# Filler matmuls in the expert step loop of the token stage, to keep TensorE busy

A Trainium2 kernel in raw Bass, reviewed for correctness before it was run.

## The reference

~~~python
import numpy as np
import jax
import jax.numpy as jnp
def _softmax(x, axis=-1):
    return jax.nn.softmax(x, axis=axis)
def _gelu(x):
    return jax.nn.gelu(x, approximate=True)
def _silu(x):
    return jax.nn.silu(x)
def _sigmoid(x):
    return jax.nn.sigmoid(x)
def _layernorm(x, axis=-1, eps=1e-05):
    m = jnp.mean(x, axis=axis, keepdims=True)
    v = jnp.var(x, axis=axis, keepdims=True)
    return (x - m) / jnp.sqrt(v + eps)
def _scatter_add(tgt, idx, src, axis=0):
    return tgt.at[idx].add(src)
def _segment_sum(src, seg, n):
    return jax.ops.segment_sum(src, seg, n)
kernel_name = 'mk_conv_attn_hybrid_d2_conv_nhwc256_r4_64897f'
def setup_inputs(seed: int=0):
    np.random.seed(seed)
    _w = jnp.asarray
    def _rec_inputs():
        import jax
        import jax.numpy as jnp
        _gk = jax.random.key(seed)
        x = 7.22e-05 + 1 * jax.random.normal(jax.random.fold_in(_gk, 1), (8, 16, 16, 64), jnp.float32)
        return x
    x = _rec_inputs()
    def _L0_conv_setup():
        import jax, jax.numpy as jnp
        import numpy as np
        N, H, W, C = (8, 16, 16, 64)
        GC = 8
        G = C // GC
        K = 3
        KK = K * K
        DK = 3
        def _dcnv4(x, dw_w, dw_b, om_w, om_b, vp_w, vp_b, op_w):
            n, h, w, c = x.shape
            xdw = jax.lax.conv_general_dilated(x, dw_w, window_strides=(1, 1), padding='SAME', dimension_numbers=('NHWC', 'HWIO', 'NHWC'), feature_group_count=c) + dw_b
            om = (xdw @ om_w + om_b).reshape(n, h, w, G, KK * 3)
            offset = om[..., :2 * KK].reshape(n, h, w, G, KK, 2)
            mask = om[..., 2 * KK:]
            value = (x @ vp_w + vp_b).reshape(n, h, w, G, GC)
            kg = (jnp.arange(K) - (K - 1) // 2).astype(jnp.float32)
            ky = jnp.repeat(kg, K)
            kx = jnp.tile(kg, K)
            base_y = jnp.arange(h, dtype=jnp.float32).reshape(1, h, 1, 1, 1)
            base_x = jnp.arange(w, dtype=jnp.float32).reshape(1, 1, w, 1, 1)
            py = base_y + ky + offset[..., 1]
            px = base_x + kx + offset[..., 0]
            y0 = jnp.floor(py)
            x0 = jnp.floor(px)
            ty = py - y0
            tx = px - x0
            n_idx = jnp.arange(n).reshape(n, 1, 1, 1, 1)
            g_idx = jnp.arange(G).reshape(1, 1, 1, G, 1)
            def gather(yi, xi):
                valid = (yi >= 0) & (yi <= h - 1) & (xi >= 0) & (xi <= w - 1)
                yc = jnp.clip(yi, 0, h - 1).astype(jnp.int32)
                xc = jnp.clip(xi, 0, w - 1).astype(jnp.int32)
                v = value[n_idx, yc, xc, g_idx]
                return v * valid[..., None].astype(value.dtype)
            v00 = gather(y0, x0)
            v01 = gather(y0, x0 + 1)
            v10 = gather(y0 + 1, x0)
            v11 = gather(y0 + 1, x0 + 1)
            sampled = ((1 - ty) * (1 - tx))[..., None] * v00 + ((1 - ty) * tx)[..., None] * v01 + (ty * (1 - tx))[..., None] * v10 + (ty * tx)[..., None] * v11
            out = jnp.einsum('nhwgkc,nhwgk->nhwgc', sampled, mask).reshape(n, h, w, c)
            return out @ op_w
        key = jax.random.key(seed)
        ks = jax.random.split(key, 6)
        s = 0.02
        return {'x': jax.random.normal(ks[0], (N, H, W, C), jnp.float32), 'dw_w': jax.random.normal(ks[1], (DK, DK, 1, C), jnp.float32) * s, 'dw_b': jnp.zeros((C,), jnp.float32), 'om_w': jax.random.normal(ks[2], (C, G * KK * 3), jnp.float32) * s, 'om_b': jnp.zeros((G * KK * 3,), jnp.float32), 'vp_w': jax.random.normal(ks[3], (C, C), jnp.float32) * s, 'vp_b': jnp.zeros((C,), jnp.float32), 'op_w': jax.random.normal(ks[4], (C, C), jnp.float32) * s}
    _L0_conv_all = _L0_conv_setup()
    _L0_conv_in = {k: v for k, v in _L0_conv_all.items() if k in ('dw_w', 'dw_b', 'om_w', 'om_b', 'vp_w', 'vp_b', 'op_w')}
    del _L0_conv_all
    def _L1_attn_setup():
        import jax, jax.numpy as jnp
        import numpy as np
        B, N, F = (4, 1024, 64)
        key = jax.random.key(seed)
        ks = jax.random.split(key, 7)
        s = 1.0 / np.sqrt(F)
        return {'x': jax.random.normal(ks[0], (B, N, F), dtype=jnp.float32), 'Wq': jax.random.normal(ks[1], (F, F), dtype=jnp.float32) * s, 'bq': jnp.zeros((F,), dtype=jnp.float32), 'Wk': jax.random.normal(ks[2], (F, F), dtype=jnp.float32) * s, 'bk': jnp.zeros((F,), dtype=jnp.float32), 'Wv': jax.random.normal(ks[3], (F, F), dtype=jnp.float32) * s, 'bv': jnp.zeros((F,), dtype=jnp.float32)}
    _L1_attn_all = _L1_attn_setup()
    _L1_attn_in = {k: v for k, v in _L1_attn_all.items() if k in ('Wq', 'bq', 'Wk', 'bk', 'Wv', 'bv')}
    del _L1_attn_all
    def _L1_ffn_setup():
        import jax, jax.numpy as jnp
        import numpy as np
        D_MODEL = 64
        N_EXPERTS = 16
        HIDDEN = 128
        SCALE = 0.02
        key = jax.random.key(seed)
        ks = jax.random.split(key, 5)
        x = jax.random.normal(ks[0], (4, 2048, D_MODEL), dtype=jnp.float32)
        gate_w = jax.random.normal(ks[1], (D_MODEL, N_EXPERTS), dtype=jnp.float32) * SCALE
        gate_b = jnp.zeros((N_EXPERTS,), dtype=jnp.float32)
        w1 = jax.random.normal(ks[2], (N_EXPERTS, D_MODEL, HIDDEN), dtype=jnp.float32) * SCALE
        w2 = jax.random.normal(ks[3], (N_EXPERTS, D_MODEL, HIDDEN), dtype=jnp.float32) * SCALE
        w3 = jax.random.normal(ks[4], (N_EXPERTS, HIDDEN, D_MODEL), dtype=jnp.float32) * SCALE
        return {'x': x, 'gate_w': gate_w, 'gate_b': gate_b, 'w1': w1, 'w2': w2, 'w3': w3}
    _L1_ffn_all = _L1_ffn_setup()
    _L1_ffn_in = {k: v for k, v in _L1_ffn_all.items() if k in ('gate_w', 'gate_b', 'w1', 'w2', 'w3')}
    del _L1_ffn_all
    return {'x': x, 'L0_conv_dw_w': _L0_conv_in['dw_w'], 'L0_conv_dw_b': _L0_conv_in['dw_b'], 'L0_conv_om_w': _L0_conv_in['om_w'], 'L0_conv_om_b': _L0_conv_in['om_b'], 'L0_conv_vp_w': _L0_conv_in['vp_w'], 'L0_conv_vp_b': _L0_conv_in['vp_b'], 'L0_conv_op_w': _L0_conv_in['op_w'], 'L1_attn_Wq': _L1_attn_in['Wq'], 'L1_attn_bq': _L1_attn_in['bq'], 'L1_attn_Wk': _L1_attn_in['Wk'], 'L1_attn_bk': _L1_attn_in['bk'], 'L1_attn_Wv': _L1_attn_in['Wv'], 'L1_attn_bv': _L1_attn_in['bv'], 'L1_ffn_gate_w': _L1_ffn_in['gate_w'], 'L1_ffn_gate_b': _L1_ffn_in['gate_b'], 'L1_ffn_w1': _L1_ffn_in['w1'], 'L1_ffn_w2': _L1_ffn_in['w2'], 'L1_ffn_w3': _L1_ffn_in['w3']}
def reference(x, L0_conv_dw_w, L0_conv_dw_b, L0_conv_om_w, L0_conv_om_b, L0_conv_vp_w, L0_conv_vp_b, L0_conv_op_w, L1_attn_Wq, L1_attn_bq, L1_attn_Wk, L1_attn_bk, L1_attn_Wv, L1_attn_bv, L1_ffn_gate_w, L1_ffn_gate_b, L1_ffn_w1, L1_ffn_w2, L1_ffn_w3):
    import jax
    import jax.numpy as jnp
    def _L0_conv_ref(x, dw_w, dw_b, om_w, om_b, vp_w, vp_b, op_w):
        import jax, jax.numpy as jnp
        import numpy as np
        N, H, W, C = (8, 16, 16, 64)
        GC = 8
        G = C // GC
        K = 3
        KK = K * K
        DK = 3
        def _dcnv4(x, dw_w, dw_b, om_w, om_b, vp_w, vp_b, op_w):
            n, h, w, c = x.shape
            xdw = jax.lax.conv_general_dilated(x, dw_w, window_strides=(1, 1), padding='SAME', dimension_numbers=('NHWC', 'HWIO', 'NHWC'), feature_group_count=c) + dw_b
            om = (xdw @ om_w + om_b).reshape(n, h, w, G, KK * 3)
            offset = om[..., :2 * KK].reshape(n, h, w, G, KK, 2)
            mask = om[..., 2 * KK:]
            value = (x @ vp_w + vp_b).reshape(n, h, w, G, GC)
            kg = (jnp.arange(K) - (K - 1) // 2).astype(jnp.float32)
            ky = jnp.repeat(kg, K)
            kx = jnp.tile(kg, K)
            base_y = jnp.arange(h, dtype=jnp.float32).reshape(1, h, 1, 1, 1)
            base_x = jnp.arange(w, dtype=jnp.float32).reshape(1, 1, w, 1, 1)
            py = base_y + ky + offset[..., 1]
            px = base_x + kx + offset[..., 0]
            y0 = jnp.floor(py)
            x0 = jnp.floor(px)
            ty = py - y0
            tx = px - x0
            n_idx = jnp.arange(n).reshape(n, 1, 1, 1, 1)
            g_idx = jnp.arange(G).reshape(1, 1, 1, G, 1)
            def gather(yi, xi):
                valid = (yi >= 0) & (yi <= h - 1) & (xi >= 0) & (xi <= w - 1)
                yc = jnp.clip(yi, 0, h - 1).astype(jnp.int32)
                xc = jnp.clip(xi, 0, w - 1).astype(jnp.int32)
                v = value[n_idx, yc, xc, g_idx]
                return v * valid[..., None].astype(value.dtype)
            v00 = gather(y0, x0)
            v01 = gather(y0, x0 + 1)
            v10 = gather(y0 + 1, x0)
            v11 = gather(y0 + 1, x0 + 1)
            sampled = ((1 - ty) * (1 - tx))[..., None] * v00 + ((1 - ty) * tx)[..., None] * v01 + (ty * (1 - tx))[..., None] * v10 + (ty * tx)[..., None] * v11
            out = jnp.einsum('nhwgkc,nhwgk->nhwgc', sampled, mask).reshape(n, h, w, c)
            return out @ op_w
        return _dcnv4(x, dw_w, dw_b, om_w, om_b, vp_w, vp_b, op_w)
    def _L1_attn_ref(x, Wq, bq, Wk, bk, Wv, bv):
        import jax, jax.numpy as jnp
        import numpy as np
        B, N, F = (4, 1024, 64)
        q = jnp.einsum('bnf,gf->bng', x, Wq) + bq
        k = jnp.einsum('bnf,gf->bng', x, Wk) + bk
        v = jnp.einsum('bnf,gf->bng', x, Wv) + bv
        scale = jnp.sqrt(jnp.asarray(F, dtype=jnp.float32))
        scores = jnp.einsum('bnd,bmd->bnm', q, k) / scale
        weights = jax.nn.softmax(scores, axis=-1)
        return jnp.einsum('bnm,bmd->bnd', weights, v)
    def _L1_ffn_ref(x, gate_w, gate_b, w1, w2, w3):
        import jax, jax.numpy as jnp
        import numpy as np
        D_MODEL = 64
        N_EXPERTS = 16
        HIDDEN = 128
        SCALE = 0.02
        n_experts = w1.shape[0]
        logits = jnp.einsum('bsd,de->bse', x, gate_w) + gate_b
        probs = jax.nn.softmax(logits, axis=-1)
        top_probs, top_idx = jax.lax.top_k(probs, 2)
        top_probs = top_probs / jnp.sum(top_probs, axis=-1, keepdims=True)
        dispatch = jnp.sum(jax.nn.one_hot(top_idx, n_experts, dtype=x.dtype) * top_probs[..., None], axis=-2)
        h1 = jnp.einsum('bsd,edh->bseh', x, w1)
        h2 = jnp.einsum('bsd,edh->bseh', x, w2)
        hidden = jax.nn.silu(h1) * h2
        expert_out = jnp.einsum('bseh,eho->bseo', hidden, w3)
        return jnp.einsum('bseo,bse->bso', expert_out, dispatch)
    def _gn(v, G=32, eps=1e-05):
        B_, H_, W_, C_ = v.shape
        g = v.reshape(B_, H_, W_, G, C_ // G)
        m = jnp.mean(g, axis=(1, 2, 4), keepdims=True)
        s = jnp.var(g, axis=(1, 2, 4), keepdims=True)
        return ((g - m) / jnp.sqrt(s + eps)).reshape(v.shape)
    def _ln_c(v, eps=1e-06):
        m = jnp.mean(v, axis=-1, keepdims=True)
        s = jnp.var(v, axis=-1, keepdims=True)
        return (v - m) / jnp.sqrt(s + eps)
    def _ln_t(v, eps=1e-05):
        m = jnp.mean(v, axis=-1, keepdims=True)
        s = jnp.var(v, axis=-1, keepdims=True)
        return (v - m) / jnp.sqrt(s + eps)
    def _to_tokens(v):
        B_, H_, W_, C_ = v.shape
        return v.reshape(B_, H_ * W_, C_)
    def _from_tokens(t, like):
        return t.reshape(like.shape)
    x = x + _L0_conv_ref(_gn(x), L0_conv_dw_w, L0_conv_dw_b, L0_conv_om_w, L0_conv_om_b, L0_conv_vp_w, L0_conv_vp_b, L0_conv_op_w)
    t = _to_tokens(x)
    t = t + _L1_attn_ref(_ln_t(t), L1_attn_Wq, L1_attn_bq, L1_attn_Wk, L1_attn_bk, L1_attn_Wv, L1_attn_bv)
    t = t + _L1_ffn_ref(_ln_t(t), L1_ffn_gate_w, L1_ffn_gate_b, L1_ffn_w1, L1_ffn_w2, L1_ffn_w3)
    x = _from_tokens(t, x)
    return x
_drawn_inputs = setup_inputs
def setup_inputs(seed=0):
    import zlib
    import numpy as np
    out = dict(_drawn_inputs(seed))
    spreads = {'L0_conv_dw_b': (0.0, 0.8),
     'L0_conv_om_b': (0.0, 0.8),
     'L0_conv_vp_b': (0.0, 0.8),
     'L1_attn_bq': (0.0, 0.538),
     'L1_attn_bk': (0.0, 0.8),
     'L1_attn_bv': (0.0, 0.1),
     'L1_ffn_gate_b': (0.0, 0.8)}
    factors = {'L0_conv_dw_w': 8.0,
     'L0_conv_om_w': 8.0,
     'L0_conv_vp_w': 8.0,
     'L0_conv_op_w': 7.552,
     'L1_ffn_gate_w': 8.0,
     'L1_ffn_w1': 8.0,
     'L1_ffn_w2': 8.0,
     'L1_ffn_w3': 8.0}
    for name, (base, spread) in spreads.items():
        noise = np.random.default_rng([zlib.crc32(name.encode()), seed]).standard_normal(out[name].shape)
        drawn = base * np.exp(spread * noise) if base else spread * noise
        out[name] = jnp.asarray(drawn.astype(out[name].dtype))
    for name, factor in factors.items():
        out[name] = (out[name] * factor).astype(out[name].dtype)
    return out
~~~

## The kernel before

This version passed the check below.

Parts that the change does not touch are left out, as marked.

~~~python
from contextlib import ExitStack
import concourse.bass as bass
from concourse import mybir
F32 = mybir.dt.float32
F32R = mybir.dt.float32r
BF16 = mybir.dt.bfloat16
I32 = mybir.dt.int32
U32 = mybir.dt.uint32
ALU = mybir.AluOpType
ACT = mybir.ActivationFunctionType
AX_X = mybir.AxisListType.X
P = 128
IMAGES, H, W, C = 8, 16, 16, 64
PIX = H * W
TT = IMAGES * PIX // P
TPI = PIX // P
GROUPS = 8
GC = C // GROUPS
TAPS = 9
OFFSETS = 2 * TAPS
OMJ = 3 * TAPS
DUO = 2
DUOS = GROUPS // DUO
QUADS = 4
SLABS = IMAGES // 2
SELS = 9
ROWS = 120
BANK = 512
PAIRS = (TAPS + 1) // 2
BATCHES = TAPS
WPI = 2 * BATCHES
TRING, PROD, LAG = 3, 4, 1
EXPERTS, HIDDEN = 16, 128
SCALE = float(C) ** -0.5
GN_EPS, LN_EPS = 1e-5, 1e-5
COUPLES = IMAGES // 2
CAP = IMAGES * PIX
DEAD = EXPERTS * CAP
ROW = C + 2
STEPS = (2 * CAP - EXPERTS) // P + EXPERTS
BLANK = 16 * ROW
BLANKS = 9
# ... lines 43 to 49 left out
KEEP = {"pair": P, "fold": 2 * 32, "rows": DUO, "vp_w": 2 * C, "vp_bias": 2 * DUO * GC, "op_w": C, "dw": TAPS,
        "dw_bias": 1, "om_b": QUADS, "kernel_at": QUADS}
START = {"om_w": QUADS * P, "sel": SELS * P, "grid": QUADS * PIX}
KEEP_COLS, START_COLS = sum(KEEP.values()), sum(START.values())
# ... lines 54 to 59 left out
def conv_stage(nc, d, t_tok, pack, pack_in, slots, blank_in):
    with ExitStack() as ctx:
        def sb(name, shape, dt=F32, where=ctx):
            return where.enter_context(nc.sbuf_tensor(name, shape, dt))
        def sem(name):
            return ctx.enter_context(nc.semaphore(name))
# ... lines 66 to 110 left out
        ps_t = [ctx.enter_context(nc.psum_tensor(f"ps_t{i}", [P, 2, BANK], F32)) for i in range(TRING)]
        ps_d = ctx.enter_context(nc.psum_tensor("ps_d", [P, BANK], F32))
        ps_m = ctx.enter_context(nc.psum_tensor("ps_m", [P, BANK], F32))
# ... lines 114 to 152 left out
        Y, X, M = 0, 1, 2
        REPS = [(Y, 0), (M, 0), (Y, 1), (M, 1), (X, 0), (Y, 2), (M, 2), (Y, 3), (M, 3), (Y, 4), (M, 4),
                (X, 1), (X, 2), (X, 3)]
        JOBS = [("om", 0), ("om", 1), ("v", 0)] + [("rep", r) for r in range(len(REPS))]
        JOBS.insert(2 * LAG + 1, ("out", 0))
        RESIDUAL_AT = 2 * LAG + 1
        TAPS_AT = (4, 5, 7, 8, 10, 11, 13, 14, 16)
        XV_AT = 6
        FIRST = [(Y, 0), (M, 0), (X, 0), (Y, 1), (M, 1), (X, 1), (Y, 2),
                 (M, 2), (X, 2), (Y, 3), (M, 3), (X, 3), (M, 4), (Y, 4)]
        BY_ACT = [job for job in FIRST if job[0] == Y or job == (X, 3)]
        BY_DVE = [job for job in FIRST if job not in BY_ACT]
        TURNED = 2
        FIRST_B = PAIRS - TURNED
# ... lines 167 to 540 left out
                    if positive(4 * s):
                        dve.wait_ge(om_ps, 4 * s)
                if positive(TAPS * s + tap):
                    dve.wait_ge(taps_done, TAPS * s + tap)
                src = xpad[:, s, tap // 3:tap // 3 + H, tap % 3:tap % 3 + W]
                if tap == 0:
                    dve.tensor_scalar(conv[:, :, :], src, dw[:, 0:1], dw_bias[:, 0:1],
                                      ALU.mult, ALU.add).then_inc(taps_done, 1)
                else:
                    dve.scalar_tensor_tensor(out=conv[:, :, :], in0=src, scalar=dw[:, tap:tap + 1],
                                             in1=conv[:, :, :], op0=ALU.mult, op1=ALU.add)\
                       .then_inc(taps_done, 1)
            def v_out(slab):
                dve.wait_ge(v_ps, slab + 1)
                if positive(2 * slab):
                    dve.wait_ge(vt_ready, 2 * slab)
                dve.tensor_tensor(v_sb[:, :, :, :, :].rearrange("p y h j c -> p y (h j c)"),
                                  ps_m[:, :].rearrange("p (y c) -> p y c", y=H),
                                  spread(vp_bias, 1, H), ALU.add).then_inc(v_done, 1)
            def weight(w, i, par):
                dve.wait_ge(sampled, WPI * i + w + 1)
                v, h = divmod(w, 2)
                if w % 4 < 2:
                    dve.wait_ge(a_filled[v // 2][h], 16 * 2 * (i + 1))
                if positive(BATCHES * i + (w - PROD) // 2 + 1):
                    dve.wait_ge(reduced, BATCHES * i + (w - PROD) // 2 + 1)
                t, p = ps_t[w % TRING], product(w, par)
                ms = slice(2 * h, 2 * h + 2)
                if v < BATCHES - 1:
                    dve.tensor_tensor(p[:, :, :], t[:, :, :],
                                      a_rep[par][:, ms, pair_taps(v // 2), :].rearrange("p m t x -> p m (t x)"),
                                      ALU.mult).then_inc(weighted, 1)
                else:
                    dve.tensor_tensor(p[:, :, :].rearrange("p m (h x) -> p m h x", h=2),
                                      t[:, :, :].rearrange("p m (h x) -> p m h x", h=2),
                                      spread(a_rep[par][:, ms, TAPS - 1, :], 2, 2), ALU.mult).then_inc(weighted, 1)
            def residual(i):
                if isinstance(i, int) and i == 0:
                    dve.wait_ge(tokens_in, 16)
                dve.wait_ge(out_ps, i + 1)
                t = t_tok[:, bass.ds(TPI * i, TPI), :].rearrange("p t c -> p (t c)")
                dve.tensor_tensor(t, ps_m[:, 0:TPI * C], t, ALU.add).then_inc(t_done, 1)
            def image(i, par, slab, at_slab, made):
                for w in range(WPI):
                    weight(w, i, par)
                    if par and made and w == 2:
                        v_out(at_slab)
                    if w == RESIDUAL_AT and not (isinstance(i, int) and i == 0):
                        residual(i - 1)
                    if slab is not None and w in TAPS_AT:
                        tap_step(TAPS_AT.index(w), slab)
            for tap in range(TAPS):
                tap_step(tap, 0)
            v_out(0)
            def first_out_mask(k):
                dve.wait_ge(rep_ps, FIRST.index((M, k)) + 1)
                if k > 1:
                    dve.wait_ge(a_done, k - 1)
                wide = 2 if k < PAIRS - 1 else 1
                sign = -1.0 if k < TURNED else 1.0
                dve.tensor_scalar(mask[k % 2][:, 0:wide, :].rearrange("p t x -> p (t x)"),
                                  first_bank(FIRST.index((M, k)))[:, 0:wide * PIX], sign, None, ALU.mult)\
                   .then_inc(first_out, 1)
            def first_abs(k):
                dve.wait_ge(rep_ps, FIRST.index((X, k)) + 1)
                dve.tensor_scalar(b[0][:, pair_taps(k), :].rearrange("p t x -> p (t x)").bitcast(I32),
                                  first_bank(FIRST.index((X, k))).bitcast(I32), 0x7FFFFFFF, None, ALU.bitwise_and)\
                   .then_inc(first_out, 1)
            def first_turn(k):
                dve.wait_ge(first_out, BY_DVE.index((X, k)) + 1)
                v = b[0][:, pair_taps(k), :]
                dve.tensor_scalar(v, v, 1.0, 1.0, ALU.min, ALU.subtract).then_inc(first_hat, 1)
            for k in range(PAIRS):
                first_out_mask(k)
                if (X, k) in BY_DVE:
                    first_abs(k)
                if k < TURNED:
                    first_turn(k)
            image(0, 0, 1, None, True)
            image(1, 1, None, 1, True)
            with dve.Fori(1, IMAGES // 2 - 1) as it:
                image(2 * it, 0, it + 1, None, True)
                image(2 * it + 1, 1, None, it + 1, True)
            image(IMAGES - 2, 0, None, None, True)
            image(IMAGES - 1, 1, None, None, False)
            residual(IMAGES - 1)
        @block.gpsimd
        def _(pool):
            pool.memset(minus_half[:, :], -0.5).then_inc(zeroed, 1)
            pool.memset(xpad[:, :, :, :], 0.0).then_inc(zeroed, 1)
            pool.memset(blank[:, :], 1.0).then_inc(blanked, 1)
            pool.wait_ge(zeroed, 2)
            pool.wait_ge(gn_steps, 5)
            pool.tensor_tensor(grstd[:, :], gvar_eps[:, :], minus_half[:, :], ALU.pow).then_inc(gn_pow, 1)
            def low_offsets(half, n):
                if half == 0 and positive(n):
                    pool.wait_ge(a_done, PAIRS * n)
                pool.wait_ge(om_high, 2 * n + half + 1)
                q = slice(2 * half, 2 * half + 2)
                pool.tensor_tensor(om_r[64:ROWS, q, :], om_f[64:ROWS, q, :], om_r[64:ROWS, q, :].bitcast(F32),
                                   ALU.subtract).then_inc(om_low, 1)
            def tables(n, par, slab):
                pool.wait_ge(keep_in, 16)
                pool.wait_ge(om_low, 2 * n + 2)
                pool.wait_ge(v_done, slab + 1)
                if positive(WPI * (n - 1)):
                    pool.wait_ge(sampled, WPI * (n - 1))
                for j in range(DUO):
                    op = pool.tensor_tensor(vt[par][:, :, j, :, :].rearrange("p h y c -> p y h c"),
                                            v_sb[:, :, par, j, :].rearrange("p y (h c) -> p y h c", h=2),
                                            spread(spread(spread(rows[:, j], 1, H), 2, 2), 3, 4), ALU.mult)
                op.then_inc(vt_ready, 1)
            def masked(k, n, par):
                pool.wait_ge(a_hat, PAIRS * n + k + 1)
                if isinstance(n, int) and n == 0:
                    pool.wait_ge(first_out, BY_DVE.index((M, k)) + 1)
                v = a[:, pair_taps(k), :]
                wide = 2 if k < PAIRS - 1 else 1
                pool.tensor_tensor(v, v, mask[(PAIRS * par + k) % 2][:, 0:wide, :], ALU.mult).then_inc(a_done, 1)
            def image(n, par, slab):
                low_offsets(0, n)
                low_offsets(1, n)
                tables(n, par, slab)
                for k in range(PAIRS):
                    masked(k, n, par)
            image(0, 0, 0)
            image(1, 1, 0)
            image(2, 0, 1)
            with pool.Fori(1, IMAGES // 2 - 1) as it:
                image(2 * it + 1, 1, it)
                image(2 * it + 2, 0, it + 1)
            image(IMAGES - 1, 1, SLABS - 1)
ATTENTION = {"q_w": P, "k_w": P, "v_w": P, "v_bias": P, "gate_w": 2 * EXPERTS, "gate_bias": EXPERTS, "ident": P,
             "ones": P, "before": P, "q_bias": 1, "k_bias": 1, "expert_row": EXPERTS, "expert_at": EXPERTS,
             "step_at": 1, "step_row": 1}
ATTENTION_COLS = sum(ATTENTION.values())
def token_stage(nc, d, out, t_tok, pack, pack_in, rows, parts, blank_in):
    K = 2 * TPI
    RING, WRING = 12, 6
    LOADS = 4
    BUSY, BUSY_FROM = 6, 26
    CHUNKS = 2 * COUPLES
    HALF = K // 2
    LN_STEPS = 2 * K + 1
    GATE_STEPS = 2 * K + 3
    with ExitStack() as ctx:
        def sb(name, shape, dt=F32):
            return ctx.enter_context(nc.sbuf_tensor(name, shape, dt))
        def ps(name):
            return ctx.enter_context(nc.psum_tensor(name, [P, 2, BANK], F32))
        def sem(name):
            return ctx.enter_context(nc.semaphore(name))
        two = range(2)
        at = {n: pack[:, cols] for n, cols in zip(ATTENTION, columns(ATTENTION))}
        ident, ones, q_bias, k_bias = at["ident"], at["ones"], at["q_bias"], at["k_bias"]
        minus_half = sb("minus_half2", [P, K])
        stats = [sb(f"ln_stats{s}", [P, K, 6]) for s in two]
        moments = [sb(f"ln_moments{s}", [P, COUPLES, K, 2]) for s in two]
        var_eps = [sb(f"ln_var{s}", [P, COUPLES, K]) for s in two]
        rstd = [sb(f"ln_rstd{s}", [P, COUPLES, K]) for s in two]
        normed = [sb(f"ln_out{s}", [P, TPI, 2, C]) for s in two]
        xt = [sb(f"xt{s}", [P, TPI * P]) for s in two]
        q_s = sb("q_s", [P, PIX])
        k_s = sb("k_s", [P, PIX])
        v_sb = [sb(f"v_tok{b}", [P, TPI, 2, C + 1]) for b in two]
        top = sb("score_max", [P, K])
        ntop = sb("score_nmax", [P, K])
        prob = sb("prob", [P, 2, TPI, PIX])
        prob_t = sb("prob_t", [P, 2, TPI, PIX])
        rsum = sb("prob_rsum", [P, K])
        logit = sb("logit", [P, K, EXPERTS])
        top8 = sb("top8", [P, K, 8])
        idx8 = sb("idx8", [P, K, 8], U32)
        gap = sb("gap", [P, K])
        gap_exp = sb("gap_exp", [P, K])
        gap_sum = sb("gap_sum", [P, K])
        chosen = sb("chosen", [P, K, 2])
        hot = sb("hot", [P, K, 2, EXPERTS])
        hots = sb("hots", [P, K, EXPERTS])
        tally = sb("tally", [P, COUPLES, EXPERTS])
        pick = sb("pick", [P, K, 2, EXPERTS])
        slot_f = sb("slot_f", [P, K, 2])
        slot_at = sb("slot_at", [P, TT, 2], I32)
        stage = sb("stage", [P, TT, 2, ROW])
        full = sb("full", [P, EXPERTS], I32)
        tiles = sb("tiles", [P, EXPERTS], I32)
        flat = sb("flat", [P, EXPERTS])
        ends = sb("ends", [P, EXPERTS])
        skip = sb("skip", [P, EXPERTS])
        past = sb("past", [P, EXPERTS])
        skipped = sb("skipped", [P, EXPERTS])
        sums = sb("sums", [P, 2])
        cols = sb("cols", [P, 2])
        table = sb("table", [2, P], I32)
        x_in = [sb(f"x_in{b}", [P, C + ROW]) for b in range(RING)]
        w_in = [sb(f"w_in{b}", [P, HIDDEN + C]) for b in range(WRING)]
        xs = [sb(f"xs{b}", [P, P]) for b in two]
        gated = [sb(f"gated{b}", [P, P]) for b in two]
        hidden = [sb(f"hidden{b}", [P, P]) for b in two]
        y_sb = [sb(f"y_sb{b}", [P, C]) for b in range(RING)]
        both = [sb(f"both{b}", [P, HALF, 2, C]) for b in range(CHUNKS)]
        added = [sb(f"added{b}", [P, HALF, C]) for b in range(CHUNKS)]
        bank_xv, bank_s, bank_p, bank_go = ps("ps_xv"), ps("ps_s"), ps("ps_p"), ps("ps_go")
        ps_x = [bank_xv[:, 0, 0:PIX], bank_go[:, 0, 0:PIX]]
        ps_qk = bank_xv[:, 0, :].rearrange("p (w x) -> p w x", w=2)
        ps_v = bank_xv[:, 1, 0:2 * P]
        ps_c = bank_xv[:, 1, 0:EXPERTS]
        ps_tab = bank_xv[0:2, 1, P:2 * P]
        ps_s = bank_s[:, :, :].rearrange("p i (t x) -> p i t x", t=TPI)
        ps_p = bank_p[:, :, :].rearrange("p i (k x) -> p i k x", k=TPI)
        ps_g = bank_go[:, 0, 0:K * EXPERTS]
        ps_r = bank_go[:, 0, K * EXPERTS:2 * K * EXPERTS]
        ps_o = bank_go[:, 1, 0:K * (C + 1)].rearrange("p (k c) -> p k c", k=K)
        ps_xt = [bank_xv[:, b, 0:P] for b in two]
        ps_h1 = [bank_s[:, b, 0:P] for b in two]
        ps_h2 = [bank_p[:, b, 0:P] for b in two]
        ps_y = [bank_go[:, b, 0:C] for b in two]
        cleared = sem("cleared2")
        ln_stat = [sem(f"ln_stat{s}") for s in two]
        ln_pow = [sem(f"ln_pow{s}") for s in two]
        ln_done = [sem(f"ln_done{s}") for s in two]
        x_ps = [sem(f"x_ps{s}") for s in two]
        x_done = [sem(f"x_done{s}") for s in two]
        qk_ps = sem("qk_ps")
        v_ps = sem("v_ps2")
        q_done = sem("q_done")
        k_done = sem("k_done")
        v_done = sem("v_done2")
        s_ps = sem("s_ps")
        max_step = sem("max_step")
        exp_done = sem("exp_done")
        p_ps = sem("p_ps")
        p_done = sem("p_done")
        o_ps = sem("o_ps")
        rsum_done = sem("rsum_done")
        res_done = sem("res_done")
        g_ps = sem("g_ps")
        g_step = sem("g_step")
        gap_done = sem("gap_done")
        gap_expd = sem("gap_expd")
        hots_done = sem("hots_done")
        tallied = sem("tallied")
        r_ps = sem("r_ps")
        pick_step = sem("pick_step")
        slot_step = sem("slot_step")
        slot_done = sem("slot_done")
        share_step = sem("share_step")
        share_done = sem("share_done")
        staged = sem("staged")
        placed = sem("placed")
        placed_last = sem("placed_last")
        c_ps = sem("c_ps")
        tab_step = sem("tab_step")
        cols_done = sem("cols_done")
        tab_ps = sem("tab_ps")
        tab_done = sem("tab_done")
        x_here = [sem(f"x_here{b}") for b in range(RING)]
        w_here = [sem(f"w_here{b}") for b in range(WRING)]
        sent = [sem(f"sent{b}") for b in range(RING)]
        xt_ps = sem("xt_ps")
        xs_done = sem("xs_done")
        h_ps = sem("h_ps")
        silu_done = sem("silu_done")
        hidden_done = sem("hidden_done")
        y_ps = sem("y_ps")
        y_done = sem("y_done")
        both_in = [sem(f"both_in{b}") for b in range(CHUNKS)]
        sum_done = sem("sum_done")
        finished = sem("finished")
        stored = sem("stored")
        out_view = out.rearrange("n h w c -> (n h w) c").rearrange("(t p) c -> p t c", p=P)
        parts_view = parts.rearrange("(t p w) c -> p t w c", p=P, w=2)
        w_rows = d["experts"]
        def table_values(eng, line, s, most):
            ahead = min(LOADS, STEPS - s)
            return nc.values_load_multi_w_load_instructions(
                table[line:line + 1, s:s + ahead], engines=(eng.engine,), min_val=0, max_val=most,
                skip_runtime_bounds_check_because="the table's entries are clamped where they are made")[1]
        def uses(s):
            return s // RING + 1
        block = ctx.enter_context(nc.Block())
# ... lines 822 to 1086 left out
        def _(act):
# ... lines 1088 to 1106 left out
            def exps(q, i):
# ... lines 1108 to 1110 left out
                for t in range(TPI):
                    k = TPI * i + t
                    act.activation(prob[:, i, t, :], ps_s[:, i, t, :], ACT.Exp, bias=ntop[:, k:k + 1], scale=SCALE)\
                       .then_inc(exp_done, 1)
            def copy_p(q, i):
# ... lines 1116 to 1208 left out
        def _(pe):
            pe.wait_ge(pack_in, 16)
            def turn(s, q):
# ... lines 1212 to 1214 left out
                for t in range(TPI):
                    mm = pe.transpose(ps_x[s][:, t * P:(t + 1) * P],
                                      normed[s][:, t, :, :].rearrange("p i c -> p (i c)"), ident)
                mm.then_inc(x_ps[s], 1)
            def project_qk(q):
                pe.wait_ge(x_done[0], q + 1)
                for c, n in enumerate(("q_w", "k_w")):
                    mm = pe.matmul(ps_qk[:, c, :], at[n], xt[0][:, :], start=True, stop=True)
                mm.then_inc(qk_ps, 1)
            def project_v(q):
                if positive(q):
                    pe.wait_ge(v_done, q)
                for t in range(TPI):
                    pe.matmul(ps_v[:, t * P:(t + 1) * P], xt[0][:, t * P:(t + 1) * P], at["v_w"], start=True, stop=False)
                    mm = pe.matmul(ps_v[:, t * P:(t + 1) * P], ones, at["v_bias"], start=False, stop=True)
                mm.then_inc(v_ps, 1)
            def scores(q):
                pe.wait_ge(q_done, q + 1)
                pe.wait_ge(k_done, q + 1)
                if positive(q):
                    pe.wait_ge(exp_done, K * q)
                for t in range(TPI):
                    for i in two:
                        h = slice(64 * i, 64 * i + 64)
                        mm = pe.matmul(ps_s[:, i, t, :], q_s[h, t * P:(t + 1) * P], k_s[h, :], start=True, stop=True)
                mm.then_inc(s_ps, 1)
            def turn_p(q):
                for i in two:
                    pe.wait_ge(exp_done, K * q + TPI * (i + 1))
                    if positive(2 * (q - 1) + i + 1):
                        pe.wait_ge(p_done, 2 * (q - 1) + i + 1)
                    for t in range(TPI):
                        for k in range(TPI):
                            mm = pe.transpose(ps_p[:, i, k, t * P:(t + 1) * P], prob[:, i, t, k * P:(k + 1) * P], ident)
                    mm.then_inc(p_ps, 1)
            def values(q):
                pe.wait_ge(v_done, q + 1)
                if positive(q):
                    pe.wait_ge(res_done, q)
                for i in two:
                    pe.wait_ge(p_done, 2 * q + i + 1)
                    for t in range(TPI):
                        for k in range(TPI):
                            mm = pe.matmul(ps_o[:, TPI * i + t, :], prob_t[:, i, k, t * P:(t + 1) * P],
                                           v_sb[q % 2][:, k, i, :], start=k == 0, stop=k == TPI - 1)
                mm.then_inc(o_ps, 1)
            def gate_product(q):
                pe.wait_ge(x_done[1], q + 1)
                for t in range(TPI):
                    mm = pe.matmul(ps_g[:, 2 * EXPERTS * t:2 * EXPERTS * (t + 1)], xt[1][:, t * P:(t + 1) * P],
                                   at["gate_w"], start=True, stop=True)
                mm.then_inc(g_ps, 1)
            def rank(q):
                pe.wait_ge(hots_done, q + 1)
                pe.matmul(ps_r, at["before"], hots[:, :, :].rearrange("p k e -> p (k e)"), start=True, stop=False)
                for k in range(K - 1):
                    pe.matmul(ps_r[:, EXPERTS * (k + 1):], ones, spread(hots[:, k, :], 1, K - 1 - k),
                              start=False, stop=False)
                if positive(q):
                    pe.wait_ge(tallied, q)
                for c in range(q):
                    pe.matmul(ps_r, ones, spread(tally[:, c, :], 1, K), start=False, stop=False)
                pe.matmul(ps_r, ones, spread(at["expert_row"], 1, K), start=False, stop=True).then_inc(r_ps, 1)
            def counts():
                pe.wait_ge(tallied, COUPLES)
                pe.wait_ge(v_done, COUPLES)
                for c in range(COUPLES):
                    mm = pe.matmul(ps_c, ones, tally[:, c, :], start=c == 0, stop=c == COUPLES - 1)
                mm.then_inc(c_ps, 1)
                pe.wait_ge(cols_done, 2)
                pe.matmul(ps_tab, cols[:, :], ident, start=True, stop=True).then_inc(tab_ps, 1)
            def keep_busy():
                pe.wait_ge(exp_done, K * COUPLES)
                pe.wait_ge(placed, 16 * BUSY_FROM)
                for _ in range(BUSY):
                    pe.matmul(bank_s[:, 0, :], ident, prob[:, 0, :, :].rearrange("p t x -> p (t x)"),
                              start=True, stop=True)
            def turn_in(s):
                b = s % RING
                pe.wait_ge(x_here[b], 32 * uses(s))
                if positive(s - 1):
                    pe.wait_ge(xs_done, s - 1)
                pe.transpose(ps_xt[s % 2], x_in[b][:, 0:2 * C], ident).then_inc(xt_ps, 1)
            def products(s):
                b = s % WRING
                pe.wait_ge(xs_done, s + 1)
                pe.wait_ge(w_here[b], 16 * (s // WRING + 1))
                if positive(s - 1):
                    pe.wait_ge(hidden_done, s - 1)
                pe.matmul(ps_h1[s % 2], w_in[b][0:C, 0:HIDDEN], xs[s % 2][0:C, :], start=True, stop=True)
                pe.matmul(ps_h2[s % 2], w_in[b][C:P, 0:HIDDEN], xs[s % 2][C:P, :], start=True, stop=True)\
                  .then_inc(h_ps, 1)
            def output(s):
                b = s % WRING
                pe.wait_ge(hidden_done, s + 1)
                if positive(s - 1):
                    pe.wait_ge(y_done, s - 1)
                pe.matmul(ps_y[s % 2], hidden[s % 2][:, :], w_in[b][:, HIDDEN:HIDDEN + C], start=True, stop=True)\
                  .then_inc(y_ps, 1)
            turn(0, 0)
            project_qk(0)
            project_v(0)
            scores(0)
            turn(0, 1)
            project_qk(1)
            turn_p(0)
            values(0)
            scores(1)
            project_v(1)
            turn(0, 2)
            project_qk(2)
            turn(1, 0)
            project_v(2)
            turn_p(1)
            gate_product(0)
            values(1)
            scores(2)
            rank(0)
            turn(0, 3)
            project_qk(3)
            project_v(3)
            turn(1, 1)
            turn_p(2)
            gate_product(1)
            values(2)
            scores(3)
            rank(1)
            turn(1, 2)
            turn_p(3)
            gate_product(2)
            values(3)
            rank(2)
            turn(1, 3)
            gate_product(3)
            rank(3)
            counts()
            keep_busy()
            turn_in(0)
            turn_in(1)
            products(0)
            for s in range(STEPS):
                if s + 2 < STEPS:
                    turn_in(s + 2)
                if s + 1 < STEPS:
                    products(s + 1)
                output(s)
def shape_arrays(np):
    ident = np.eye(P, dtype=np.float32)
    pair = np.zeros((P, P), np.float32)
    for r in range(P):
        pair[r, r] = pair[r, r ^ 1] = 0.5
    fold = np.zeros((P, 2, 32), np.float32)
    for r in range(P):
        for h in range(2):
            fold[r, h, GC * h + 4 * (r // 64) + r % 4] = 1.0
    rows = (np.arange(P)[:, None] // 16 % DUO == np.arange(DUO)).astype(np.float32)
    sel = np.zeros((P, SELS, P), np.float32)
    at = np.arange(P)
    for which in range(SELS):
        for part in (0, 64):
            sel[part + 8 * min(which, 6) + at // 16, which, at] = 1.0
        if which in (0, 1, 6):
            sel[ROWS, which], sel[ROWS + 1, which] = -(at % 16), 1.0
        if which in (2, 3, 7):
            sel[ROWS, which], sel[ROWS + 2, which] = -(at % 16), 1.0
    grid = np.zeros((P, QUADS, H, W), np.float32)
    grid[ROWS] = 1.0
    grid[ROWS + 1] = np.arange(H)[:, None]
    grid[ROWS + 2] = np.arange(W)[None, :]
    kernel_at = np.zeros((P, QUADS), np.float32)
    for q in range(QUADS):
        for r, (tap, kind) in enumerate(places(q)):
            step = (tap % 3 - 1, tap // 3 - 1, 0)[kind]
            for part in (0, 64):
                kernel_at[part + 8 * r:part + 8 * r + 8, q] = step
    first = np.zeros((P, 1), np.float32)
    first[0] = 1.0
    expert_at = np.arange(EXPERTS, dtype=np.float32)[None, :]
    step_at = at.astype(np.float32).reshape(P, 1)
    return {"ident": ident, "pair": pair, "ones": np.ones((P, P), np.float32),
            "before": (at[:, None] < at[None, :]).astype(np.float32), "expert_row": first * expert_at * CAP,
            "expert_at": np.repeat(expert_at, P, 0), "step_at": step_at, "step_row": step_at * P,
            "fold": fold.reshape(P, -1), "rows": rows, "sel": sel.reshape(P, -1),
            "grid": grid.reshape(P, -1), "kernel_at": kernel_at}
def places(q):
    y, x, m = 1, 0, 2
    rows = [(2 * q, y), (2 * q + 1, y), (2 * q, x), (2 * q + 1, x), (2 * q, m), (2 * q + 1, m)]
    return rows + ([(TAPS - 1, (y, x, m)[q])] if q < 3 else [])
def laid_out(inputs, np):
    f = {k: np.asarray(v) for k, v in inputs.items()}
    rows = lambda v: np.ascontiguousarray(np.repeat(v.reshape(1, -1), P, 0))
    twice = lambda a: np.ascontiguousarray(np.concatenate([a, a], 0))
    om = f["L0_conv_om_w"].reshape(C, GROUPS, OMJ)
    bias = f["L0_conv_om_b"].reshape(GROUPS, OMJ)
    om_w = np.zeros((C, QUADS, P), om.dtype)
    om_b = np.zeros((P, QUADS), bias.dtype)
    for q in range(QUADS):
        for r, (tap, kind) in enumerate(places(q)):
            j = 2 * TAPS + tap if kind == 2 else 2 * tap + kind
            for part in (0, 64):
                om_w[:, q, part + 8 * r:part + 8 * r + 8] = om[:, :, j]
                om_b[part + 8 * r:part + 8 * r + 8, q] = bias[:, j]
    op = f["L0_conv_op_w"].reshape(DUOS, DUO, 2, 4, C).transpose(0, 2, 1, 3, 4)
    op_w = np.zeros((DUOS, 32, C), op.dtype)
    op_w[:, 0:16] = op.reshape(DUOS, 16, C)
    vp_bias = np.repeat(np.tile(f["L0_conv_vp_b"].reshape(DUOS, DUO * GC), (1, 2)), 32, 0)
    vp_w = np.zeros((2, C, 2, C), f["L0_conv_vp_w"].dtype)
    vp_w[0, :, 0] = vp_w[1, :, 1] = f["L0_conv_vp_w"]
    vp_w = vp_w.reshape(P, -1)
    x_turned = f["x"].reshape(SLABS, 2, PIX, C).transpose(1, 3, 0, 2).reshape(P, -1)
    def couple(m):
        both = np.zeros((2, C, 2, m.shape[1]), m.dtype)
        both[0, :, 0] = both[1, :, 1] = m
        return both.reshape(P, -1)
    v_bias = np.zeros((P, 2, C), f["L1_attn_bv"].dtype)
    v_bias[0] = f["L1_attn_bv"]
    experts = np.concatenate([np.concatenate([f["L1_ffn_w1"], f["L1_ffn_w2"]], 1), f["L1_ffn_w3"]], 2)
    return {
        "q_w": couple(f["L1_attn_Wq"].T), "k_w": couple(f["L1_attn_Wk"].T), "v_w": couple(f["L1_attn_Wv"].T),
        "q_bias": twice(f["L1_attn_bq"].reshape(C, 1)), "k_bias": twice(f["L1_attn_bk"].reshape(C, 1)),
        "v_bias": v_bias.reshape(P, -1), "gate_w": couple(f["L1_ffn_gate_w"]), "gate_bias": rows(f["L1_ffn_gate_b"]),
        "experts": np.ascontiguousarray(experts.reshape(EXPERTS * P, -1)),
        "x": f["x"], "x_turned": np.ascontiguousarray(x_turned),
        "dw": twice(f["L0_conv_dw_w"].reshape(TAPS, C).T), "dw_bias": twice(f["L0_conv_dw_b"].reshape(C, 1)),
        "om_w": twice(om_w.reshape(C, -1)), "om_b": om_b, "vp_w": vp_w,
        "vp_bias": np.ascontiguousarray(vp_bias), "op_w": op_w.reshape(P, C),
    }
def packed(arrays, np):
    packs = {"keep": KEEP, "start": START, "attention": ATTENTION}
    members = {name for pack in packs.values() for name in pack}
    side = {p: np.ascontiguousarray(np.concatenate([arrays[n] for n in pack], 1)) for p, pack in packs.items()}
    return {**{n: a for n, a in arrays.items() if n not in members}, **side}
def program(nc, d, out):
    rows = nc.dram_tensor("rows", (DEAD + P, ROW), F32).ap()
    parts = nc.dram_tensor("parts", (2 * TT * P, C), F32).ap()
    with ExitStack() as ctx:
        t_tok = ctx.enter_context(nc.sbuf_tensor("t_tok", [P, TT, C], F32))
        pack = ctx.enter_context(nc.sbuf_tensor("attention_pack", [P, ATTENTION_COLS], F32))
        pack_in = ctx.enter_context(nc.semaphore("pack_in"))
        blank_in = ctx.enter_context(nc.semaphore("blank_in"))
        conv_stage(nc, d, t_tok, pack, pack_in, rows, blank_in)
        token_stage(nc, d, out, t_tok, pack, pack_in, rows, parts, blank_in)
def kernel(**inputs):
    import numpy as np
    import concourse.bacc as bacc
    from concourse.bass_utils import run_bass_kernel_spmd
    arrays = packed({**laid_out(inputs, np), **shape_arrays(np)}, np)
    nc = bacc.Bacc("TRN2", target_bir_lowering=False, num_devices=1)
    d = {name: nc.dram_tensor(f"in_{name}", a.shape, mybir.dt.from_np(a.dtype), kind="ExternalInput").ap()
         for name, a in arrays.items()}
    out = nc.dram_tensor("out", (IMAGES, H, W, C), F32, kind="ExternalOutput").ap()
    program(nc, d, out)
    result = run_bass_kernel_spmd(nc, [{f"in_{name}": a for name, a in arrays.items()}], core_ids=[0])
    return result.results[0]["out"]
~~~

## The change

The expert loop leaves TensorE idle while other engines move each step's operands, and a long enough idle spell drops its clock. The change issues one extra 128-column fp32 matmul per step, after the next step's `products`, so that the array has work while it waits for `hidden`. The filler multiplies `ident` by a slice of `prob` and writes PSUM columns that no later instruction reads, so the results should stay the same.

~~~diff
--- before.py
+++ after.py
@@ -677,8 +677,9 @@
 def token_stage(nc, d, out, t_tok, pack, pack_in, rows, parts, blank_in):
     K = 2 * TPI
     RING, WRING = 12, 6
     LOADS = 4
+    STEP_BUSY = 128
     BUSY, BUSY_FROM = 6, 26
     CHUNKS = 2 * COUPLES
     HALF = K // 2
     LN_STEPS = 2 * K + 1
@@ -1356,8 +1357,9 @@
                 if s + 2 < STEPS:
                     turn_in(s + 2)
                 if s + 1 < STEPS:
                     products(s + 1)
+                    pe.matmul(bank_xv[:, 0, P:P + STEP_BUSY], ident, prob[:, 0, 0, 0:STEP_BUSY], start=True, stop=True)
                 output(s)
 def shape_arrays(np):
     ident = np.eye(P, dtype=np.float32)
     pair = np.zeros((P, P), np.float32)
~~~

## The check

The check is the build for the chip, then a run in the instruction-level simulator with its race detector on. The run must end, and the outputs must be finite and agree with the reference within bounds. The ways it can end:

A. it passes
B. a data race: two accesses to the same memory (SBUF, PSUM or DRAM) that nothing orders, a PSUM bank conflict among them
C. a semaphore race: a wait that different increments can meet, or an increment or clear that is not ordered with a wait and can change what the wait sees
D. deadlock or hang: instructions wait on each other for ever, whether the build finds the cycle, the simulator stops, or the run times out
E. NaN or inf turns up in an output or on the way
F. wrong values: finite, but they differ from the reference by more than the check allows
G. a read of memory that was never written or still holds another tile's data, or an access out of bounds
H. the build refuses the kernel: no space, an operand or instruction that the hardware rules do not allow, or a check of the builder such as low-precision accumulation
I. the chip stops the program with an error

## The review, before the run

**What is added.** For each s with s + 1 < STEPS, TensorE writes `bank_xv[:, 0, P:P + STEP_BUSY]`. STEPS = 4080 // 128 + 16 = 47, so the filler runs 46 times. It has no wait and no increment of its own.

**Operands: safe.** `ident` lies in `pack`, and TensorE has waited on `pack_in`. `prob` is last written by the exps. `keep_busy` already did `pe.wait_ge(exp_done, K * COUPLES)` on the same engine, and the attention phase is then over. Partitions 0 to 127 and columns 0:128 are in range.

**Build: safe.** The output is fp32, 128 columns, inside one bank (128..255 of 512). `keep_busy` uses the same kind of operands at 512 columns.

**Semaphores: safe.** Nothing is added to `h_ps`, `xt_ps` or `y_ps`. The increment of `products` stays on its own second matmul. No new wait means no new cycle.

**Bytes and accumulation: safe.** Columns 128:256 of bank 0 held `ps_x[0]` and `ps_qk`. `scores(3)` waited for the last `q_done` and `k_done`, so those are dead. `start=True` clears written-bits over the whole bank, as the Trainium skill's "PSUM — Partial Sum Buffer" says, but not data. Only finished transposes share this bank in the loop, and nothing accumulates onto them.

**Bank sharing: the doubtful place.** `ps_xt = [bank_xv[:, b, 0:P] for b in two]`, so even steps' transposed inputs live in bank 0, the filler's bank. The columns differ, but the same PSUM page says that a TensorE write and a VectorE or ScalarE read of one bank and quadrant collide even at disjoint columns. They must be ordered by bank.

TensorE's order in trip s is `turn_in(s + 2)`, `products(s + 1)`, filler, `output(s)`.

- Odd s: bank 0 holds step s + 1. `products(s + 1)` did `pe.wait_ge(xs_done, s + 2)`, so that copy is finished. The step s + 2 copy reads bank 1. Safe.
- Even s: `turn_in(s + 2)` has just put step s + 2 into bank 0 and incremented `xt_ps`. The evacuation into `xs[0]` may start at once. The filler follows `products(s + 1)`, which guarantees `xs_done` only up to s + 2, the copies of steps 0..s + 1. The copy of step s + 2 would make it s + 3, and TensorE waits for that only in the next trip's `products(s + 2)`.

Take s = 0. `turn_in(2)` fills `bank_xv[:, 0, 0:128]`. `products(1)` needs `xs_done >= 2`. The filler writes `bank_xv[:, 0, 128:256]` while the copy of step 2, which makes `xs_done` 3, may be reading the bank. This repeats for even s from 0 to 44, 23 trips. At s = 45 there is no `turn_in(47)`, and `products(46)` waits for the bank 0 copy.

**Could the other side order it?** The copying engine is in omitted code. It needs `products(s)` finished before it overwrites `xs[s % 2]`, but that precedes this filler. Even `h_ps >= s + 2` fires before the filler. Only something downstream of `output(s)`, such as a `y_ps >= s + 1` wait ahead of the step s + 2 copy, would order the copy after the filler. That holds if one engine runs y(s) before xs(s + 2), or if silu(s + 1) follows y(s) and the copy follows hidden(s + 1). Splitting four evacuations over two engines and transposing two steps ahead make that less likely, though the shown code does not exclude it.

The old code gave each half of `ps_xt`, `ps_h1`, `ps_h2` and `ps_y` its own bank, so its waits never needed to cover a neighbour's columns. A filler aimed at bank (s + 1) % 2 would be covered by the wait in `products(s + 1)`.

**Least trust:** the fixed bank index 0 in the filler's output.

Chances: A 26, B 67, C 1, D 1, E 1, F 1, G 1, H 1, I 1.

Forecast: B

## The result

The version failed with a data race.

~~~text
PsumBankConflict: PSUM bank conflict (core 0): DVE READ(ps_xv) and the earlier PE WRITE(ps_xv) both use PSUM bank 0, partitions 0-31, and nothing orders them: the earlier instruction is PE instruction #1351 and engine DVE is only synchronized with PE instructions through #1348. Two engines may not access one 2048-byte PSUM bank within the same 32-partition quadrant at the same time, reads included and whether or not their bytes overlap (here partitions 0-127 on PE and 0-127 on DVE): the bank is one single-ported RAM per partition and the hardware does not arbitrate. On trn2 the NEFF runs to completion and NRT reports TRAINIUM_NC_ERROR_TYPE_PSUM_COLLISION (NRT_EXEC_COMPLETED_WITH_ERR, code 1004), a colliding read can return corrupted data and a colliding Activation or DVE write is mostly dropped; measured for every pairing of a PE write, an Activation read or write and a DVE read or write in one block, clean across quadrants and across banks. Order the two with a semaphore wait, or put them on different banks. (neuron-cc's scheduler fences such pairs, in a pass concourse does not run; Tile serializes the accesses to each PSUM bank.)
Prior Instruction I-5655 :  PE Matmult out=[dt.float32@ps_xv_set+128:[[1024, 128], [1, 128]]] in=[dt.float32@prob_set:[[1024, 128], [1, 128]], dt.float32@attention_pack_set+560:[[980, 128], [1, 128]]] start_tensor_calc=True stop_tensor_calc=True tile_size=(128, 128) tile_position=(0, 0) 
Current Instruction I-3950 : DVE TensorCopy wait:S[h_ps]>=1 out=[dt.float32@xs0_set:[[128, 128], [1, 128]]] in=[dt.float32@ps_xv_set:[[1024, 128], [1, 128]]]  update:S[xs_done]++1
~~~

## The repair

A later version passed the same check. Against the failing version:

~~~diff
--- before.py
+++ after.py
@@ -672,19 +672,18 @@
             image(IMAGES - 1, 1, SLABS - 1)
 ATTENTION = {"q_w": P, "k_w": P, "v_w": P, "v_bias": P, "gate_w": 2 * EXPERTS, "gate_bias": EXPERTS, "ident": P,
              "ones": P, "before": P, "q_bias": 1, "k_bias": 1, "expert_row": EXPERTS, "expert_at": EXPERTS,
              "step_at": 1, "step_row": 1}
 ATTENTION_COLS = sum(ATTENTION.values())
 def token_stage(nc, d, out, t_tok, pack, pack_in, rows, parts, blank_in):
     K = 2 * TPI
     RING, WRING = 12, 6
     LOADS = 4
-    STEP_BUSY = 128
     BUSY, BUSY_FROM = 6, 26
     CHUNKS = 2 * COUPLES
     HALF = K // 2
     LN_STEPS = 2 * K + 1
     GATE_STEPS = 2 * K + 3
     with ExitStack() as ctx:
         def sb(name, shape, dt=F32):
             return ctx.enter_context(nc.sbuf_tensor(name, shape, dt))
         def ps(name):
@@ -750,18 +749,19 @@
         ps_s = bank_s[:, :, :].rearrange("p i (t x) -> p i t x", t=TPI)
         ps_p = bank_p[:, :, :].rearrange("p i (k x) -> p i k x", k=TPI)
         ps_g = bank_go[:, 0, 0:K * EXPERTS]
         ps_r = bank_go[:, 0, K * EXPERTS:2 * K * EXPERTS]
         ps_o = bank_go[:, 1, 0:K * (C + 1)].rearrange("p (k c) -> p k c", k=K)
         ps_xt = [bank_xv[:, b, 0:P] for b in two]
         ps_h1 = [bank_s[:, b, 0:P] for b in two]
         ps_h2 = [bank_p[:, b, 0:P] for b in two]
         ps_y = [bank_go[:, b, 0:C] for b in two]
+        ps_go_spare = [bank_go[:, b, 2 * P:3 * P] for b in two]
         cleared = sem("cleared2")
         ln_stat = [sem(f"ln_stat{s}") for s in two]
         ln_pow = [sem(f"ln_pow{s}") for s in two]
         ln_done = [sem(f"ln_done{s}") for s in two]
         x_ps = [sem(f"x_ps{s}") for s in two]
         x_done = [sem(f"x_done{s}") for s in two]
         qk_ps = sem("qk_ps")
         v_ps = sem("v_ps2")
         q_done = sem("q_done")
@@ -1301,21 +1301,22 @@
                 pe.wait_ge(xs_done, s + 1)
                 pe.wait_ge(w_here[b], 16 * (s // WRING + 1))
                 if positive(s - 1):
                     pe.wait_ge(hidden_done, s - 1)
                 pe.matmul(ps_h1[s % 2], w_in[b][0:C, 0:HIDDEN], xs[s % 2][0:C, :], start=True, stop=True)
                 pe.matmul(ps_h2[s % 2], w_in[b][C:P, 0:HIDDEN], xs[s % 2][C:P, :], start=True, stop=True)\
                   .then_inc(h_ps, 1)
             def output(s):
                 b = s % WRING
-                pe.wait_ge(hidden_done, s + 1)
                 if positive(s - 1):
                     pe.wait_ge(y_done, s - 1)
+                pe.matmul(ps_go_spare[s % 2], ident, ones, start=True, stop=True)
+                pe.wait_ge(hidden_done, s + 1)
                 pe.matmul(ps_y[s % 2], hidden[s % 2][:, :], w_in[b][:, HIDDEN:HIDDEN + C], start=True, stop=True)\
                   .then_inc(y_ps, 1)
             turn(0, 0)
             project_qk(0)
             project_v(0)
             scores(0)
             turn(0, 1)
             project_qk(1)
             turn_p(0)
@@ -1352,19 +1353,18 @@
             keep_busy()
             turn_in(0)
             turn_in(1)
             products(0)
             for s in range(STEPS):
                 if s + 2 < STEPS:
                     turn_in(s + 2)
                 if s + 1 < STEPS:
                     products(s + 1)
-                    pe.matmul(bank_xv[:, 0, P:P + STEP_BUSY], ident, prob[:, 0, 0, 0:STEP_BUSY], start=True, stop=True)
                 output(s)
 def shape_arrays(np):
     ident = np.eye(P, dtype=np.float32)
     pair = np.zeros((P, P), np.float32)
     for r in range(P):
         pair[r, r] = pair[r, r ^ 1] = 0.5
     fold = np.zeros((P, 2, 32), np.float32)
     for r in range(P):
         for h in range(2):
~~~

## Which parts matter

Each of these was run through the same check:

- only the part of the repair at lines 759 to 759 (from `cleared = sem("cleared2")`) of the failing version: failed with a data race, as before
- only the part of the repair at lines 1361 to 1361 (from `pe.matmul(bank_xv[:, 0, P:P + STEP_BUSY], ident, prob[:, 0, 0, 0:STEP_`) of the failing version: passed the check

## Why

The failing line is the filler, `pe.matmul(bank_xv[:, 0, P:P + STEP_BUSY], ident, prob[:, 0, 0, 0:STEP_BUSY], start=True, stop=True)`. It always writes bank 0 of `ps_xv`. By `ps_xt = [bank_xv[:, b, 0:P] for b in two]`, that bank also holds the transposed input of every even step. The columns differ (128..255 against 0..127), but the bank and the partitions are the same.

The order in trip s = 0 gives the message:

- `turn_in(2)` transposes into `ps_xt[0]` and increments `xt_ps`.
- `products(1)` waits for `xs_done` at 2, which covers the copies of steps 0 and 1 only, and issues two matmuls.
- The filler writes bank 0. It has no wait of its own.
- DVE may copy `ps_xt[0]` into `xs[0]` as soon as step 2's transpose is done and `products(0)` has finished with `xs[0]`.

The reported DVE instruction fits that copy. Its output is `xs0_set`, its input is the first 128 columns of `ps_xv_set`, and it carries `wait:S[h_ps]>=1`, the count that `products(0)` produces.

The numbers agree too. If waits are not numbered, the transpose, the two products and the filler are four consecutive PE instructions. With the filler at #1351, the transpose is #1348, which is exactly how far DVE is "only synchronized". The numbering rule itself is not shown, and the DVE code is left out, so the trip is inferred from `xs0`, `h_ps>=1` and this spacing.

The first PE wait on `xs_done` that covers the copy is in `products(2)`, which needs it at 3. It comes one trip after the filler. By the same PE-side counts every even s from 0 to 44 is exposed, unless the omitted DVE code orders later copies differently. The tool reported one conflict.

The runs of parts decide what cures it. Deleting the filler line alone passed. Adding only `ps_go_spare` failed as before, since that line just names a view. Deleting `STEP_BUSY = 128` is tidying, because the run that deleted only the filler line passed without it. The change to `output(s)` was not run by itself; as it leaves the old filler in place, nothing in it would order that write against the copy.

Deleting the line is a real cure: the conflicting write is gone. The rest of the repair restores filler work in a different place. `ps_go_spare[s % 2]` lies in the bank of `ps_y[s % 2]`, columns 256..383, beyond the 64 that `ps_y` uses. The new order puts `pe.wait_ge(y_done, s - 1)` first, so from s = 2 the copy out of that bank for step s - 2 has finished before the filler writes. Step s's own copy has to follow the `y_ps` increment of the matmul after the filler.

For s = 0 and s = 1 there is no `y_done` wait, and safety rests on earlier waits. The full repair passed, but which wait covers those two trips is not traced here. Using `ones` instead of `prob` is not what removes the conflict, which was over PSUM.

A filler kept in its old place but aimed at bank `(s + 1) % 2` would also be ordered: `products(s + 1)` has waited for that bank's copy, and the bank's next copy needs `turn_in(s + 3)`, which follows. This is not run.

The evidence does not show whether any filler saves time.

## On a chip

Yes, if the two overlap in time. The Trainium skill's "PSUM — Partial Sum Buffer" says that a TensorE write and a VectorE access in one bank and quadrant raise `PSUM_COLLISION` even at disjoint columns, end the run with status 1004 and mostly give the reader wrong data, here the expert inputs in `xs[0]`. How often the copy and the filler would meet is a matter of timing that nothing shown measures.

## The review in hindsight

The review was right. The deciding step was counting `xs_done` at the filler: "The filler follows `products(s + 1)`, which guarantees `xs_done` only up to s + 2, the copies of steps 0..s + 1", while `turn_in(s + 2)` had already refilled the same bank. Its example, s = 0 with the copy of step 2, fits the reported instructions.

It also judged ordering by bank and not by columns, which is why the disjoint ranges 0..127 and 128..255 did not close the question.

What it left open was the consumer's side: a `y_ps >= s + 1` wait ahead of the copy would have ordered it after the filler. The copying code is left out, so this could not be settled by reading. The message settles it: DVE's copy waits on `h_ps>=1`, and DVE is synchronized with PE only through #1348, short of the filler at #1351.

## What to carry to other kernels

When an instruction is added that writes "spare" PSUM columns, list every other user of that bank and quadrant, because two engines conflict there even at disjoint columns. Check both directions at the exact point of insertion: the last access to the bank by another engine must be known to have finished, and the next one must be made to wait until after the new write. In a software-pipelined loop, compute which step's data is in the bank at that point and compare it with the semaphore count already waited for. A place to consider for a scratch write is just after the wait that frees its bank and before the matmul whose increment releases the next reader; check there too that no accumulation group is open in that bank, since a `start=True` write clears the bank's written-bits.
